# Two-layer attention and feed-forward network with top-two expert routing

A Trainium2 kernel in raw Bass, and a series of changes to it. Each change is traced through the code, then its result is given.

The kernel loops over four batches of 1024 tokens by 128 features, and each engine runs its own `Fori(0, B)` program. Inside a batch, after the first layer, a software pipeline of `CYCLES` = 67 steps interleaves attention scores, exponentials and value products with at most one side task per cycle, taken from the `SIDE` table and mostly computed in PSUM bank `SIDE_BANK`. TensorE does the matmuls and transposes, many of the matmuls as three products of high and low float parts; ScalarE does activations and exponentials, and VectorE does statistics, softmax pieces, scans and PSUM evacuation. GpSimd does SBUF elementwise work, and SyncE issues the DMAs. Inside the batch loop, ordering between engines comes almost entirely from `Signal` semaphores, whose target `at(b, k)` is `b * per + k + start`, with `own()` making VectorE wait for its own earlier `chain` steps.

## The inputs

The reference program's inputs, by name, type and shape:

~~~text
L0_attn_x: float32 [4, 1024, 128]
L0_attn_Wk: float32 [128, 128]
L0_attn_Wq: float32 [128, 128]
L0_attn_Wv: float32 [128, 128]
L0_attn_Wa: float32 [128, 128]
L0_attn_Wb: float32 [128, 128]
L0_ffn_w1_w: float32 [512, 128]
L0_ffn_w1_s: float32 [512]
L0_ffn_w2_w: float32 [512, 128]
L0_ffn_w2_s: float32 [512]
L0_ffn_h1_w: float32 [512, 512]
L0_ffn_h1_s: float32 [512]
L0_ffn_h2_w: float32 [512, 512]
L0_ffn_h2_s: float32 [512]
L0_ffn_w3_w: float32 [128, 512]
L0_ffn_w3_s: float32 [128]
L1_attn_Wq: float32 [128, 512]
L1_attn_bq: float32 [512]
L1_attn_Wk: float32 [128, 512]
L1_attn_bk: float32 [512]
L1_attn_Wv: float32 [128, 512]
L1_attn_bv: float32 [512]
L1_attn_Wo: float32 [512, 128]
L1_attn_bo: float32 [128]
L1_attn_alpha: float32 [8, 64]
L1_attn_aug_param: float32 [1, 8, 64]
L1_attn_ln_scale: float32 [128]
L1_attn_ln_bias: float32 [128]
L1_ffn_W_qkv: float32 [128, 384]
L1_ffn_b_qkv: float32 [384]
L1_ffn_W_gate: float32 [128, 8]
L1_ffn_b_gate: float32 [8]
L1_ffn_W_experts: float32 [8, 128, 128]
L1_ffn_b_experts: float32 [8, 128]
~~~

## The kernel

This version passes the check below. Parts that the changes do not touch are left out, as marked.

~~~python
from contextlib import ExitStack
import concourse.bass as bass
from concourse import mybir
ALU = mybir.AluOpType
ACT = mybir.ActivationFunctionType
F32 = mybir.dt.float32
F32R = mybir.dt.float32r
I32 = mybir.dt.int32
AX = mybir.AxisListType
P = 128
B, S, D = 4, 1024, 128
NT = S // P
CH = 512
NCH = S // CH
TPC = CH // P
HID = 512
KM = HID // P
H1, HD1 = 8, 64
HM, HDM = 16, 8
GH = 4
NG = HM // GH
E = 8
QUAD = 32
LN_EPS, LN1_EPS = 1e-5, 1e-6
SAFE = 40.0
EXA = 4
UNITS = NG * NT * GH
QUADS = NG * NCH * NT
LAG = 2
RING = 12
S_BANKS, S_FIRST = 6, 2
ACC_BANK, SIDE_BANK = 6, 7
L1_BANKS = ((0, 4), (0, 6))
MAX_BANKS, SC_BANKS = (2, 6), (2, 3, 6, 7)
H_BANKS = ((0, 1, 2, 3), (4, 5, 6, 7))
W3_BANKS, GT_BANKS = (0, 4), (1, 7)
PV_BANKS = (4, 5, 4, 5, 4, 5, 2, 3)
T_BANKS = (5, 6)
QK_BANKS = ((2, 3), (4, 5), (2, 3), (4, 5), (0, 1), (6, 7), (6, 7))
MQ_BANKS = (0, 1)
STK_BANKS = (6, 7, 6, 6)
NAT_LAST_BANK = 0
SIDE = {0: ("qk", 5), 1: ("qk", 6), 2: ("mv", 1), 3: ("q", 7), 4: ("mv", 2), 5: ("k", 7), 6: ("hs", 0), 7: ("hs", 1),
        8: ("ht", 0), 9: ("ht", 1), 11: ("nat", 0), 12: ("v", 0), 13: ("v", 1), 14: ("v", 2), 15: ("s", 0), 16: ("cT", 0),
        17: ("s", 1), 18: ("eb", 0), 19: ("nat", 1), 20: ("v", 3), 21: ("s", 2), 22: ("eb", 1), 23: ("v", 4), 24: ("s", 3),
        25: ("v", 5), 26: ("s", 4), 27: ("nat", 2), 28: ("v", 6), 29: ("s", 5), 30: ("v", 7), 31: ("s", 6), 32: ("ex", 0),
        33: ("s", 7), 34: ("ex", 1), 35: ("nat", 3), 36: ("o", 0), 37: ("o", 1), 38: ("o", 2), 39: ("o", 3), 40: ("ex", 2),
        41: ("ex", 3), 42: ("ex", 4), 43: ("nat", 4), 44: ("o", 4), 45: ("o", 5), 46: ("o", 6), 47: ("o", 7), 48: ("ex", 5),
        49: ("ex", 6), 50: ("ex", 7), 51: ("nat", 5), 52: ("ex", 8), 53: ("ex", 9), 54: ("ex", 10), 55: ("ex", 11),
        56: ("ex", 12), 57: ("ex", 13), 58: ("ex", 14), 59: ("nat", 6), 60: ("ex", 15), 61: ("xT", 0), 62: ("xT", 1),
        63: ("r", 0), 64: ("r", 1), 66: ("nat", 7)}
CYCLES = QUADS + LAG + 1
X_STATS_AT, X_NORM_AT = 37, 49
GATE_AT, TOP_AT, HEAD_EXP_AT = 10, 12, 10
O_NORM_AT = 48
_W1, _H1, _H2, _W3 = (0, 1), (2, 3, 4, 5), (6, 7, 8, 9), (10,)
W_BLOCKS = _W1 + _W1 + _H1 + _H1 + _H2 + _W3 + _H2 + _W3
COL = {}
_at = 0
for _name, _n in (("w1s", KM), ("w2s", KM), ("h1s", KM), ("h2s", KM), ("w3s", 1), ("bq", KM), ("bk", KM),
                  ("bv", KM), ("aug", KM), ("alpha", KM), ("mbq", 1), ("mbk", 1), ("row24", 1)):
    COL[_name] = _at
    _at += _n
NCOL = _at
CI, CO, CHD, CBM, CSEL, CMASK = 0, 128, 256, 288, 304, 816
NCST = 816 + NT * E
FW1, FW2, FH1, FH2, FW3 = 0, HID, 2 * HID, 2 * HID + KM * HID, 2 * HID + 2 * KM * HID
NFW = FW3 + KM * D
FW_PART = 2 * NFW // 3
FW_HALVES = (slice(0, FW_PART), slice(FW_PART, NFW))
LQ, LK, LV, LM, LG, LE = 0, HID, 2 * HID, 3 * HID, 3 * HID + 3 * D, 3 * HID + 3 * D + E
NLW = LE + E * D
class Signal:
    def __init__(self, ctx, nc, name, per, start=0):
        self.sem, self.per, self.name, self.given = ctx.enter_context(nc.semaphore(name)), per, name, 0
        self.start = start
    def at(self, b, k):
        return b * self.per + k + self.start
    def check(self):
        assert self.given == self.per, (self.name, self.given, self.per)
def build_program(nc, x, fw, lw, aw, wo, cst, cols, rows, bexp, out):
    with ExitStack() as ctx:
        def sb(name, shape, dt=F32):
            return ctx.enter_context(nc.sbuf_tensor(name, shape, dt))
        def sem(name):
            return ctx.enter_context(nc.semaphore(name))
        def sig(name, per=1, start=0):
            return Signal(ctx, nc, name, per, start)
# ... lines 89 to 102 left out
        iflag = sb("iflag", [P, 2], I32)
        ident, ones = cst_sb[:, CI:CI + P], cst_sb[:, CO:CO + P]
        xres = sb("xres", [P, NT, D])
        xnext = sb("xnext", [P, NT, D])
# ... lines 107 to 127 left out
        def hidden(buf, part, kk):
            if buf < 2:
                return hid[:, buf, part, kk, :]
            return spl[:, 2 * part + kk // 2, (kk % 2) * CH:(kk % 2 + 1) * CH]
# ... lines 132 to 150 left out
        ps = ctx.enter_context(nc.psum_tensor("ps", [P, 8, CH], F32))
# ... lines 152 to 197 left out
        stored = sig("stored", 32, 1)
        def col(name, k=0):
            return cols_sb[:, COL[name] + k:COL[name] + k + 1]
        def up(signal, ins, n=1):
            signal.given += n
            return ins.then_inc(signal.sem, n)
# ... lines 204 to 216 left out
        def var_terms(tiles):
            tl = slice(tiles[0], tiles[-1] + 1)
            return lnw[:, 2, tl], lnw[:, 3, tl]
# ... lines 220 to 222 left out
        def _(sp):
            def load_x(i):
                return sp.dma_start(xnext[:, :, :], x[bass.ds(i, 1)].rearrange("o (t p) d -> p (o t) d", p=P))
# ... lines 226 to 248 left out
            with sp.Fori(0, B) as b:
# ... lines 250 to 257 left out
                for j, which, first in ((1, 0, True), (1, 1, False), (0, 0, True), (0, 1, False)):
                    dst = (q_st, k_st)[j]
                    reps = ((0, 2), (1,))[which] if j == 0 else ((0, 1), (2,))[which]
                    if j == 1:
                        sp.wait_ge(kfill_ok.sem, kfill_ok.at(b, NG - 1))
                    else:
                        sp.wait_ge(qfill_ok.sem, qfill_ok.at(b, NG - 1))
                    if first:
                        sp.wait_ge(mq_hi.sem, mq_hi.at(b, 4))
# ... lines 267 to 284 left out
        def _(v):
            n = [0]
            def done(ins, mark=None):
                ins.then_inc(setup_v, 1)
                n[0] += 1
                if mark:
                    marks[mark] = n[0]
            def so_far():
                v.wait_ge(setup_v, n[0])
# ... lines 294 to 346 left out
            with v.Fori(0, B) as b:
                k = [0]
                def step(ins):
                    k[0] += 1
                    up(chain, ins)
                def own(but=0):
                    v.wait_ge(chain.sem, chain.at(b, k[0] - but))
# ... lines 354 to 360 left out
                def split_rest(lo, hi, bank, c, sig_mm, n_mm, sig_hi, sig_lo):
                    v.wait_ge(sig_hi.sem, sig_hi.at(b, n_mm))
                    up(sig_lo, v.tensor_tensor(lo[:, c * CH:(c + 1) * CH], ps[:, bank, :],
                                               hi[:, c * CH:(c + 1) * CH].bitcast(F32), ALU.subtract))
                def split_hidden(n_, buf, m):
                    src = act32[n_ % 3]
                    up(hid_hi, v.tensor_copy(hidden(buf, 0, m), src))
                    v.wait_ge(hid_hi.sem, hid_hi.at(b, n_ + 1))
                    up(hid_lo, v.tensor_tensor(hidden(buf, 1, m), src, hidden(buf, 0, m).bitcast(F32), ALU.subtract))
# ... lines 370 to 378 left out
                def row_maximum(t):
                    v.wait_ge(max_mm.sem, max_mm.at(b, t + 1))
                    bank = MAX_BANKS[t % 2]
                    up(row_max, v.tensor_reduce(mx[:, t:t + 1], ps[:, bank:bank + 2, :], AX.XY, ALU.max))
# ... lines 383 to 387 left out
                def act_units(first, first_hid, buf):
                    for m in range(KM):
                        v.wait_ge(h_act.sem, h_act.at(b, first + m + 1))
                        split_hidden(first_hid + m, buf, m)
# ... lines 392 to 417 left out
                def block_stats(c):
                    tiles = range(c * TPC, (c + 1) * TPC)
                    layer_norm_stats(v, step, own, xres, tiles, mean, LN_EPS)
                    up(var_ok, v.tensor_tensor(var[:, tiles[0]:tiles[-1] + 1], *var_terms(tiles), ALU.add))
                def block_normalise(c):
                    v.wait_ge(rstd_ok.sem, rstd_ok.at(b, c + 1))
                    up(ln_ok, normalise(xres, xnv, range(c * TPC, (c + 1) * TPC)))
                def product(u, bank):
                    c, m = u // KM, u % KM
                    v.wait_ge(qk_mm.sem, qk_mm.at(b, 2 * u + 2))
                    v.wait_ge(q_copy.sem, q_copy.at(b, u + 1))
                    up(prod_ok, v.scalar_tensor_tensor(prods[u], ps[:, bank, :], col("bk", m),
                                                       qz[:, m, c * CH:(c + 1) * CH], ALU.add, ALU.mult))
                def mq_rest(i):
                    c, j = i // 2, 1 - i % 2
                    v.wait_ge(mq_hi.sem, mq_hi.at(b, i + 1))
                    up(mq_lo, v.scalar_tensor_tensor(spl[:, 2 * j + 1, c * CH:(c + 1) * CH], ps[:, MQ_BANKS[i % 2], :],
                                                     col(("mbq", "mbk")[j]), spl[:, 2 * j, c * CH:(c + 1) * CH].bitcast(F32),
                                                     ALU.add, ALU.subtract))
                def mq_maximum(i):
                    c, j = i // 2, 1 - i % 2
                    v.wait_ge(mq_hi.sem, mq_hi.at(b, i + 1))
                    step(v.tensor_reduce(qk_max[:, 2 * j + c:2 * j + c + 1], spl[:, 2 * j, c * CH:(c + 1) * CH].bitcast(F32),
                                         AX.X, ALU.max, apply_absolute_value=True))
# ... lines 442 to 501 left out
                with v.If(need_max > 0):
                    for gt in range(NG * NT):
                        g4, t = gt // NT, gt % NT
                        for g in range(GH):
                            n_ = gt * GH + g
# ... lines 507 to 509 left out
                            v.tensor_reduce(mbuf[:, QUAD * g + 3 * HDM:QUAD * g + 3 * HDM + 1],
                                            ps[:, (0 if n_ % 2 == 0 else 2):(2 if n_ % 2 == 0 else 4), :],
                                            AX.XY, ALU.max, negate=True).then_inc(gen_mx.sem, 1)
                        v.wait_ge(gen_T.sem, gen_T.at(b, gt + 1))
                        qs = q_st[:, g4, t * P:(t + 1) * P]
                        v.tensor_tensor(qs, qs.bitcast(F32), ps[:, 4 + gt % 2, 0:P], ALU.add).then_inc(gen_add.sem, 1)
                with v.Else():
                    v.sem_inc(gen_mx.sem, gen_mx.per)
                    v.sem_inc(gen_add.sem, gen_add.per)
                gen_mx.given, gen_add.given = gen_mx.per, gen_add.per
                def softmax8_shift(src, top, shifted, signal):
                    step(v.tensor_reduce(sm[:, top, 0:NT], src, AX.X, ALU.max))
                    own()
                    up(signal, v.tensor_tensor(w3d(shifted), src, over_e(top), ALU.subtract))
                def softmax8_divide(exp_done, of, to):
                    v.wait_ge(exp_done.sem, exp_done.at(b, 1))
                    step(v.tensor_reduce(sm[:, 3, 0:NT], w3d(of), AX.X, ALU.add))
                    own()
                    step(v.reciprocal(sm[:, 4, 0:NT], sm[:, 3, 0:NT]))
                    own()
                    return v.tensor_tensor(to, w3d(of), over_e(4), ALU.mult)
                def head_logits(c):
                    v.wait_ge(hs_mm.sem, hs_mm.at(b, c + 1))
                    up(head_in, v.tensor_copy(sm[:, 6, c * TPC * H1:(c + 1) * TPC * H1].rearrange("p (t m j) -> p t m j", t=TPC, m=KM),
                                              ps[:, SIDE_BANK, :].rearrange("p (t m q) -> p t m q", t=TPC, m=KM)[:, :, :, 0:P // HD1]))
                def top_two():
                    gate, left = w3d(6), sm[:, 8, :]
                    for r in range(2):
                        src = gate if r == 0 else w3d(8)
                        step(v.tensor_reduce(sm[:, 0, 0:NT], src, AX.X, ALU.max))
                        own()
                        step(v.tensor_tensor(w3d(1), src, over_e(0), ALU.is_ge))
                        own()
                        step(v.tensor_tensor_scan(sm[:, 3, :], cst_sb[:, CMASK:CMASK + NT * E], sm[:, 1, :], 0.0,
                                                  ALU.mult, ALU.add))
                        own()
                        step(v.scalar_tensor_tensor(sm[:, 9 + r, :], sm[:, 3, :], 1.0, sm[:, 1, :], ALU.is_equal, ALU.mult))
                        own()
                        if r == 0:
                            step(v.scalar_tensor_tensor(left, sm[:, 9, :], -4.0, sm[:, 6, :], ALU.mult, ALU.add))
                            own()
                    step(v.tensor_tensor(sm[:, 9, :], sm[:, 9, :], sm[:, 10, :], ALU.add))
                    own()
                    up(comb_ok, v.tensor_tensor(sm[:, 11, :], sm[:, 6, :], sm[:, 9, :], ALU.mult))
                def value_copy(u):
                    m = u // NCH
# ... lines 556 to 560 left out
                def states(u):
# ... lines 562 to 568 left out
                    init = 0.0 if c == 0 else v1[(u - 1) % 4][:, CH - 1:CH]
                    up(scan_ok, v.tensor_tensor_scan(chunk, decay[:, m:m + 1].broadcast_to([P, CH]), chunk, init, ALU.mult, ALU.add))
                def experts(i):
                    t, h = i // 2, i % 2
                    v.wait_ge(ex_mm.sem, ex_mm.at(b, i + 1))
                    if i == 0:
                        v.wait_ge(eb_ok.sem, eb_ok.at(b, 2))
                        v.wait_ge(comb_ok.sem, comb_ok.at(b, 1))
                    for q in range(E // 2):
                        e = h * (E // 2) + q
# ... lines 579 to 591 left out
                def copy_out(n_):
                    v.wait_ge(mp_mm.sem, mp_mm.at(b, (n_ + 1) * NT))
                    if n_ == 0:
                        v.wait_ge(hsT_mm.sem, hsT_mm.at(b, 2))
                    up(oT_ok, v.tensor_copy(oT[n_ % 2], ps[:, ACC_BANK, :]))
                def attention_out(n_):
                    g4, c = n_ // NCH, n_ % NCH
                    v.wait_ge(oN_mm.sem, oN_mm.at(b, n_ + 1))
                    oN = ps[:, NAT_LAST_BANK if n_ == 2 * NG - 1 else SIDE_BANK, :].rearrange("p (i n) -> p i n", n=QUAD)
                    step(v.reciprocal(rec, oN[:, :, HDM]))
                    own()
                    up(att_ok, v.tensor_tensor(
                        att[:, c * TPC:(c + 1) * TPC, g4 * GH * HDM:(g4 + 1) * GH * HDM].rearrange("p t (h n) -> p t h n", n=HDM),
                        oN[:, :, 0:HDM].rearrange("p (t h) n -> p t h n", h=GH),
                        rec.rearrange("p (t h) -> p t h", h=GH).unsqueeze(3).broadcast_to([P, TPC, GH, HDM]), ALU.mult))
                def out_bias(c):
                    v.wait_ge(z_ok.sem, z_ok.at(b, 8))
                    v.wait_ge(o_mm.sem, o_mm.at(b, c + 1))
                    up(o_ok, v.tensor_tensor(xnv[:, c * TPC:(c + 1) * TPC, :], ps[:, SIDE_BANK, :].rearrange("p (t d) -> p t d", d=D),
                                             rows_sb[:, 0:D].unsqueeze(1).broadcast_to([P, TPC, D]), ALU.add))
                    v.wait_ge(o_ok.sem, o_ok.at(b, c + 1))
                every = range(NT)
                for k_ in range(CYCLES):
# ... lines 615 to 641 left out
                        out_bias(i // TPC)
                        layer_norm_stats(v, step, own, xnv, range(i + 1 - TPC, i + 1), mean, LN1_EPS)
                        ins = v.tensor_tensor(var[:, i + 1 - TPC:i + 1], *var_terms(range(i + 1 - TPC, i + 1)), ALU.add)
                        up(var_ok, ins)
                    elif what == "ex":
                        experts(i)
                    elif what == "xT":
                        split_rest(xt_lo, xt_hi, SIDE_BANK, i, xT_mm, 3 + i, x_hi, x_lo)
                    elif what == "r":
                        v.wait_ge(z_ok.sem, z_ok.at(b, 8))
                        split_rest(spl[:, 1], spl[:, 0], SIDE_BANK, i, r_mm, i + 1, r_hi, r_lo)
                    if k_ == GATE_AT:
                        v.wait_ge(mv_ok.sem, mv_ok.at(b, 3))
                        own()
                        softmax8_shift(glog3, 5, 7, g_sub)
                    if k_ == TOP_AT:
                        up(attn_ok, softmax8_divide(hs_exp, 2, attn3))
                        own()
                        step(softmax8_divide(g_exp, 8, w3d(6)))
                        own()
                        top_two()
                    if k_ == X_STATS_AT:
                        v.wait_ge(x_in.sem, x_in.at(b, 32))
                        layer_norm_stats(v, step, own, xnext, every, mean1, LN_EPS)
                        up(var1_ok, v.tensor_tensor(var1, *var_terms(every), ALU.add))
                    if k_ == X_STATS_AT + 1:
                        v.wait_ge(rstd1_ok.sem, rstd1_ok.at(b, 2))
                        up(stats1_ok, v.scalar_tensor_tensor(shift1, mean1, -1.0, rstd1, ALU.mult, ALU.mult))
                    if O_NORM_AT <= k_ < O_NORM_AT + 4:
                        if k_ == O_NORM_AT:
                            v.wait_ge(rstd_ok.sem, rstd_ok.at(b, 4))
                        pair = range(2 * (k_ - O_NORM_AT), 2 * (k_ - O_NORM_AT) + 2)
                        ins = normalise(xnv, xnv, pair)
# ... lines 675 to 679 left out
        def _(g_):
            g_.memset(half, -0.5).then_inc(half_set, 1)
            g_.wait_ge(half_set, 1)
            g_.wait_ge(var1_ok.sem, 1)
            g_.tensor_tensor(rstd1, var1, half, ALU.pow).then_inc(rstd1_ok.sem, 1)
            bigf, h_ = big[:, :, :, :].rearrange("p a g n -> p (a g n)"), FW_HALVES[1]
            g_.wait_ge(fw_hi_ok, 2)
            g_.tensor_tensor(bigf[:, h_], bigf[:, h_], fw_sb[:, h_].bitcast(F32), ALU.subtract).then_inc(fw_dif, 1)
            g_.wait_ge(lw_hi_ok, 1)
            g_.tensor_tensor(lw_lo[:, :], wk[:, 0:NLW], lw_hi[:, :].bitcast(F32), ALU.subtract).then_inc(lw_ok, 1)
            with g_.Fori(0, B) as b:
                def inverse_root(c, n_):
                    tl = slice(c * TPC, (c + 1) * TPC)
                    g_.wait_ge(var_ok.sem, var_ok.at(b, n_))
                    up(rstd_ok, g_.tensor_tensor(rstd[:, tl], var[:, tl], half[:, tl], ALU.pow))
                for c in range(NCH):
                    inverse_root(c, c + 1)
                one24 = col("row24").broadcast_to([P, S])
                for g4 in range(1, NG):
                    g_.wait_ge(w3_mm.sem, w3_mm.at(b, 2))
                    up(kfill_ok, g_.tensor_tensor(k_st[:, g4, :], one24, one24, ALU.mult))
                for g4 in range(1, NG):
                    g_.wait_ge(bnd_ok.sem, bnd_ok.at(b, 1))
                    up(qfill_ok, g_.tensor_tensor(q_st[:, g4, :], bias_q[:, g4:g4 + 1].broadcast_to([P, S]), one24, ALU.mult))
                for u in range(NCH * KM):
                    m, c = u // NCH, u % NCH
                    sl = slice(c * CH, (c + 1) * CH)
                    g_.wait_ge(aug_ok.sem, aug_ok.at(b, u + 1))
                    g_.wait_ge(scan_ok.sem, scan_ok.at(b, u + 1))
                    up(qs_ok, g_.tensor_tensor(qz[:, m, sl], qz[:, m, sl], v1[u % 4], ALU.mult))
                    g_.wait_ge(qs_ok.sem, qs_ok.at(b, u + 1))
                    up(z_ok, g_.tensor_tensor(qz[:, m, sl], qz[:, m, sl], xn[:, (u % 2) * CH:(u % 2 + 1) * CH], ALU.add))
                g_.wait_ge(var1_ok.sem, var1_ok.at(b, 2))
                up(rstd1_ok, g_.tensor_tensor(rstd1, var1, half, ALU.pow))
                for c in range(NCH):
                    inverse_root(c, c + 3)
                g_.wait_ge(o_norm.sem, o_norm.at(b, 1))
                up(o_scaled, g_.tensor_tensor(xnv, xnv, rows_sb[:, D:2 * D].unsqueeze(1).broadcast_to([P, NT, D]), ALU.mult))
                g_.wait_ge(o_scaled.sem, o_scaled.at(b, 1))
                up(o_done, g_.tensor_tensor(xnv, xnv, rows_sb[:, 2 * D:3 * D].unsqueeze(1).broadcast_to([P, NT, D]), ALU.add))
                g_.wait_ge(ex_ok.sem, ex_ok.at(b, 2 * NT))
                up(msum_ok, g_.tensor_tensor(moe, moe, moe2, ALU.add))
                g_.wait_ge(msum_ok.sem, msum_ok.at(b, 1))
                for c in range(NCH):
                    tl = slice(c * TPC, (c + 1) * TPC)
                    g_.wait_ge(att_ok.sem, att_ok.at(b, 2 * NG - 1 + c))
                    up(sum_ok[c], g_.tensor_tensor(att[:, tl, :], att[:, tl, :], moe[:, tl, :], ALU.add))
                g_.wait_ge(o_done.sem, o_done.at(b, 1))
# ... lines 728 to 734 left out
        def _(a):
            def normalise_next(signal):
                for t in range(NT):
                    ins = a.activation(xn0[:, t, :], xnext[:, t, :], ACT.Identity, bias=shift1[:, t:t + 1],
                                       scale=rstd1[:, t:t + 1])
                ins.then_inc(signal, 1)
# ... lines 741 to 747 left out
            for c in range(NCH):
                a.wait_ge(xT_mm.sem, c + 1)
                a.activation(xt_hi[:, c * CH:(c + 1) * CH], ps[:, 4 + c, :], ACT.Copy).then_inc(x_hi.sem, 1)
            bigf = big[:, :, :, :].rearrange("p a g n -> p (a g n)")
            for i in range(2):
                a.wait_ge(fw_in[i], 16)
                a.activation(fw_sb[:, FW_HALVES[i]], bigf[:, FW_HALVES[i]], ACT.Copy).then_inc(fw_hi_ok, 1)
            a.wait_ge(lw_in, 16)
            a.activation(lw_hi[:, :], wk[:, 0:NLW], ACT.Copy).then_inc(lw_hi_ok, 1)
            for c in range(NCH):
                a.wait_ge(r_mm.sem, c + 1)
                a.activation(spl[:, 0, c * CH:(c + 1) * CH], ps[:, c, :], ACT.Copy).then_inc(r_hi.sem, 1)
            a.wait_ge(lw_ok, 1)
            a.wait_ge(wide_ok, 1)
            with a.Fori(0, B) as b:
                def split_head(hi, bank, c, sig_mm, n_mm, sig_hi):
                    a.wait_ge(sig_mm.sem, sig_mm.at(b, n_mm))
                    up(sig_hi, a.activation(hi[:, c * CH:(c + 1) * CH], ps[:, bank, :], ACT.Copy))
# ... lines 766 to 777 left out
                def gelu_units(first, first_hid, name, banks):
                    for m in range(KM):
                        n_ = first_hid + m
                        a.wait_ge(h_mm.sem, h_mm.at(b, first + m + 1))
                        a.wait_ge(hid_lo.sem, hid_lo.at(b, n_ - 2))
                        up(h_act, a.activation(act32[n_ % 3], ps[:, banks[m], :], ACT.Gelu, scale=col(name, m)))
                def silu_g(c):
                    a.wait_ge(w3_mm.sem, w3_mm.at(b, c + 1))
                    up(w3_act, a.activation(gT[:, c * CH:(c + 1) * CH], ps[:, W3_BANKS[c], :], ACT.Silu, scale=col("w3s")))
                a.wait_ge(msum_ok.sem, msum_ok.at(b, 0))
                silu_units(0)
# ... lines 789 to 801 left out
                def q_unit(u, bank):
                    c, m = u // KM, u % KM
                    if u == 0:
                        a.wait_ge(fin_ok.sem, fin_ok.at(b, 0))
                        a.wait_ge(stored.sem, stored.at(b, 0))
                    a.wait_ge(qk_mm.sem, qk_mm.at(b, 2 * u + 1))
                    up(q_copy, a.activation(qz[:, m, c * CH:(c + 1) * CH], ps[:, bank, :], ACT.Identity, bias=col("bq", m)))
                def mq_head(i):
                    c, j = i // 2, 1 - i % 2
                    a.wait_ge(mq_mm.sem, mq_mm.at(b, i + 1))
                    up(mq_hi, a.activation(spl[:, 2 * j, c * CH:(c + 1) * CH], ps[:, MQ_BANKS[i % 2], :], ACT.Identity,
                                           bias=col(("mbq", "mbk")[j])))
                def stacked(i):
                    c, j = i // 2, 1 - i % 2
                    a.wait_ge(stk_mm.sem, stk_mm.at(b, i + 1))
                    dst, src = (q_st, k_st)[j][:, 0, c * CH:(c + 1) * CH], ps[:, STK_BANKS[i], :]
                    if j == 0:
                        a.wait_ge(bnd_ok.sem, bnd_ok.at(b, 1))
                        up(stk_ok, a.activation(dst, src, ACT.Identity, bias=bias_q[:, 0:1]))
                    else:
                        up(stk_ok, a.activation(dst, src, ACT.Identity, bias=col("row24")))
                def augment(u):
                    m, c = u // NCH, u % NCH
                    if u == 0:
                        a.wait_ge(hs_mm.sem, hs_mm.at(b, 2))
                    if u >= 2:
                        a.wait_ge(z_ok.sem, z_ok.at(b, u - 1))
                    up(aug_ok, a.activation(xn[:, (u % 2) * CH:(u % 2 + 1) * CH], qz[:, m, c * CH:(c + 1) * CH], ACT.Tanh,
                                            scale=half_aug[:, m:m + 1]))
                mq_head(0)
                mq_head(1)
                q_unit(0, QK_BANKS[0][0])
                q_unit(1, QK_BANKS[1][0])
                split_head(xt_hi, T_BANKS[1], 1, xT_mm, 2, x_hi)
                mq_head(2)
                mq_head(3)
                q_unit(2, QK_BANKS[2][0])
                stacked(0)
                a.activation(mrow2[:, 0:1], ones[:, 0:1], ACT.Exp)
                q_unit(3, QK_BANKS[3][0])
                stacked(1)
                stacked(2)
                q_unit(4, QK_BANKS[4][0])
                stacked(3)
                for k_ in range(CYCLES):
                    for e_ in range(2 * k_, 2 * k_ + 2) if k_ < QUADS else ():
                        a.wait_ge(ms_mm.sem, ms_mm.at(b, e_ + 1))
                        if 2 * e_ >= RING:
                            a.wait_ge(mp_mm.sem, mp_mm.at(b, (2 * e_ - RING) // GH + 1))
# ... lines 851 to 856 left out
                    elif what == "q":
                        q_unit(i, SIDE_BANK)
                    elif what == "hs":
                        a.wait_ge(hsT_mm.sem, hsT_mm.at(b, i + 1))
                        up(hsT_in, a.activation(xn[:, i * CH:(i + 1) * CH], ps[:, SIDE_BANK, :], ACT.Copy))
                    elif what == "s":
                        augment(i)
                    elif what == "xT":
                        split_head(xt_hi, SIDE_BANK, i, xT_mm, 3 + i, x_hi)
                    elif what == "r":
                        a.wait_ge(z_ok.sem, z_ok.at(b, 8))
                        split_head(spl[:, 0], SIDE_BANK, i, r_mm, 1 + i, r_hi)
                    if k_ == HEAD_EXP_AT:
                        a.wait_ge(hs_sub.sem, hs_sub.at(b, 1))
                        up(hs_exp, a.activation(sm[:, 2, :], sm[:, 1, :], ACT.Exp, scale=HD1 ** -0.5))
                    if k_ == HEAD_EXP_AT + 1:
                        a.wait_ge(g_sub.sem, g_sub.at(b, 1))
                        up(g_exp, a.activation(sm[:, 8, :], sm[:, 7, :], ACT.Exp))
                    if X_NORM_AT <= k_ < X_NORM_AT + NT:
                        t = k_ - X_NORM_AT
                        if t == 0:
                            a.wait_ge(stats1_ok.sem, stats1_ok.at(b, 2))
                            a.wait_ge(o_mm.sem, o_mm.at(b, 2))
                        ins = a.activation(xn0[:, t, :], xnext[:, t, :], ACT.Identity, bias=shift1[:, t:t + 1],
                                           scale=rstd1[:, t:t + 1])
                        if t == NT - 1:
                            up(xn0_ok, ins)
                for c in range(NCH):
                    a.wait_ge(sum_ok[c].sem, sum_ok[c].at(b, 1))
                    up(g2_ok, a.activation(qz[:, c // NCH, c * CH:(c + 1) * CH], big[:, 1, 2, c * CH:(c + 1) * CH], ACT.Silu))
        @block.tensor
        def _(t_):
            def mm(out_, lhsT, rhs, start, stop, **kw):
                return t_.matmul(out_, lhsT, rhs, start=start, stop=stop, **kw)
            def split3(out_, l_hi, l_lo, r_hi_, r_lo_, start=True, stop=True):
                mm(out_, l_hi, r_hi_, start, False)
                mm(out_, l_hi, r_lo_, False, False)
                return mm(out_, l_lo, r_hi_, False, stop)
            def with_high(out_, l_hi, l_lo, r_hi_):
                mm(out_, l_hi, r_hi_, True, False)
                mm(out_, l_lo, r_hi_, False, False)
            def full2(out_, w, r_hi_, r_lo_, start=True, stop=True):
                mm(out_, w, r_hi_.bitcast(F32), start, False)
                return mm(out_, w, r_lo_.bitcast(F32), False, stop)
            def transposes(src, bank, c):
                for i in range(TPC):
                    ins = t_.transpose(ps[:, bank, i * P:(i + 1) * P], src[:, c * TPC + i, :], ident)
                ins.then_inc(xT_mm.sem, 1)
            t_.wait_ge(aw_in, 16)
            waT, wkk, wq, wv, wbT = (xn[:, i * D:(i + 1) * D] for i in range(5))
            mm(ps[:, 0, 0:D], waT, wkk, True, True).then_inc(setup_p, 1)
            mm(ps[:, 1, D:2 * D], wv, wbT, True, True)
            t_.wait_ge(setup_v, marks["Wa Wk"])
            mm(ps[:, 1, 0:D], wq, xn[:, 5 * D:6 * D], True, True).then_inc(setup_p, 1)
            t_.wait_ge(small_in, 48)
            t_.wait_ge(xn0_ok.sem, 1)
# ... lines 913 to 919 left out
            t_.wait_ge(setup_v, marks["flags"])
            mm(ps[:, 2, 0:1], ones, flags[:, 0:1], True, True).then_inc(setup_p, 1)
            t_.wait_ge(wide_ok, 1)
            mm(ps[:, 3, 0:1], ones, flags[:, 0:1], True, True)
            t_.wait_ge(setup_v, marks["half Wo"])
            for m in range(KM):
                ins = mm(ps[:, 0, 0:D], ones, wo_sb[:, m * D:(m + 1) * D], m == 0, m == KM - 1)
            ins.then_inc(setup_p, 1)
            wide = t_.value_load(iflag[0:1, 0:1], min_val=0, max_val=1)
            with t_.Fori(0, B) as b:
                def xT(c):
                    return xt_hi[:, c * CH:(c + 1) * CH], xt_lo[:, c * CH:(c + 1) * CH]
                def tok(t):
                    return xt_hi[:, t * P:(t + 1) * P], xt_lo[:, t * P:(t + 1) * P]
                def lwp(at, n=P):
                    return lw_hi[:, at:at + n], lw_lo[:, at:at + n]
# ... lines 936 to 953 left out
                def block_wait(n_):
                    s_ = wblk_in[n_ % 2]
                    t_.wait_ge(s_.sem, s_.at(b, 16 * (n_ // 2 + 1)))
# ... lines 957 to 994 left out
                def score_products(n_):
                    h, jt = n_ // NT, n_ % NT
                    sl = slice(h * CH, (h + 1) * CH)
                    split3(ps[:, SC_BANKS[n_ % 4], :], *tok(jt), spl[:, 0, sl], spl[:, 1, sl], True, False)
# ... lines 999 to 1024 left out
                def g_transposes(c):
                    t_.wait_ge(w3_act.sem, w3_act.at(b, c + 1))
                    for i in range(TPC):
                        ins = t_.transpose(ps[:, GT_BANKS[c], i * P:(i + 1) * P], gT[:, c * CH + i * P:c * CH + (i + 1) * P], ident)
                    ins.then_inc(gnat_mm.sem, 1)
# ... lines 1030 to 1078 left out
                def qk_unit(u):
                    c, m = u // KM, u % KM
                    for bank, base in zip(QK_BANKS[u], (LQ, LK)):
                        up(qk_mm, split3(ps[:, bank, :], *lwp(base + m * P), *xT(c)))
# ... lines 1083 to 1088 left out
                def values_unit(i):
                    for t in range(3 * i, min(3 * i + 3, NT)):
                        at = (t % 3) * (D + E)
                        ins = split3(ps[:, SIDE_BANK, at:at + D + E], *tok(t), *lwp(LM + 2 * D, D + E))
                    up(mv_mm, ins)
# ... lines 1094 to 1146 left out
                gen_mm.given, gen_T.given = gen_mm.per, gen_T.per
                t_.wait_ge(gen_add.sem, gen_add.at(b, NG * NT))
                def m_scores(k_):
                    g4, c, jt = k_ // (NCH * NT), k_ // NT % NCH, k_ % NT
# ... lines 1151 to 1156 left out
                    elif k_ % (NCH * NT) == 0:
                        t_.wait_ge(stk_in[g4 - 1].sem, stk_in[g4 - 1].at(b, stk_in[g4 - 1].per))
                    if k_ >= 1:
                        t_.wait_ge(ms_exp.sem, ms_exp.at(b, 2 * k_ - 1))
# ... lines 1161 to 1182 left out
                def side_free(k_):
                    at = max(n_ for n_ in SIDE if n_ < k_)
                    what, i = SIDE[at]
                    if what == "ht":
                        t_.wait_ge(head_in.sem, head_in.at(b, 2))
                    elif what == "nat":
                        t_.wait_ge(att_ok.sem, att_ok.at(b, i + 1))
                    elif what == "v":
                        t_.wait_ge(v_copy.sem, v_copy.at(b, i + 1))
                    elif what == "s":
                        t_.wait_ge(u1_ok.sem, u1_ok.at(b, i + 1))
                    elif what == "cT":
                        t_.wait_ge(cT_ok.sem, cT_ok.at(b, 1))
                    elif what == "eb":
                        t_.wait_ge(eb_ok.sem, eb_ok.at(b, i + 1))
                    elif what == "o":
                        t_.wait_ge(o_ok.sem, o_ok.at(b, i // TPC + 1))
                    elif what == "ex":
                        t_.wait_ge(ex_ok.sem, ex_ok.at(b, i + 1))
                    elif what == "xT":
                        t_.wait_ge(x_lo.sem, x_lo.at(b, 3 + i))
                    elif what == "r":
                        t_.wait_ge(r_lo.sem, r_lo.at(b, i + 1))
                for k_ in range(CYCLES):
# ... lines 1207 to 1217 left out
                    elif what == "q":
                        c, m = i // KM, i % KM
                        t_.wait_ge(mv_ok.sem, mv_ok.at(b, 2))
                        up(qk_mm, split3(side, *lwp(LQ + m * P), *xT(c)))
                    elif what == "k":
                        c, m = i // KM, i % KM
                        t_.wait_ge(mv_ok.sem, mv_ok.at(b, 3))
                        up(qk_mm, split3(side, *lwp(LK + m * P), *xT(c)))
                    elif what == "mv":
                        if i == 1:
# ... lines 1228 to 1231 left out
                    elif what == "hs":
# ... lines 1233 to 1235 left out
                        for m in range(KM):
                            ins = mm(ps[QUAD * m:QUAD * (m + 1), SIDE_BANK, :], cst_sb[:, CHD:CHD + QUAD], prods[i * KM + m], True, True)
                        up(hsT_mm, ins)
                    elif what == "ht":
                        t_.wait_ge(hsT_in.sem, hsT_in.at(b, 2))
                        if i:
                            t_.wait_ge(head_in.sem, head_in.at(b, i))
                        for q in range(TPC):
                            ins = t_.transpose(side[:, q * P:(q + 1) * P], xn[:, (i * TPC + q) * P:(i * TPC + q + 1) * P], ident)
                        up(hs_mm, ins)
                    elif what == "nat":
                        side_free(k_)
                        t_.wait_ge(oT_ok.sem, oT_ok.at(b, i + 1))
                        bank = NAT_LAST_BANK if i == 2 * NG - 1 else SIDE_BANK
                        for q in range(TPC):
                            ins = t_.transpose(ps[:, bank, q * P:(q + 1) * P], oT[i % 2][:, q * P:(q + 1) * P], ident)
                        up(oN_mm, ins)
                    elif what == "v":
                        side_free(k_)
                        m, c = i // NCH, i % NCH
                        up(v_mm, split3(side, *lwp(LV + m * P), *xT(c)))
                    elif what == "s":
                        side_free(k_)
                        m, c = i // NCH, i % NCH
                        if i == 0:
                            t_.wait_ge(attn_ok.sem, attn_ok.at(b, 1))
                        for q in range(TPC):
                            for j in range(P // HD1):
                                w = attn3[:, c * TPC + q, 2 * m + j:2 * m + j + 1].broadcast_to([P, HD1])
                                ins = mm(ps[HD1 * j:HD1 * (j + 1), SIDE_BANK, q * P:(q + 1) * P], w, ident, True, True)
                        up(bc_mm, ins)
                    elif what == "cT":
                        side_free(k_)
                        t_.wait_ge(comb_ok.sem, comb_ok.at(b, 1))
                        mm(side[:, 0:1], ones, ones[:, 0:1], True, True)
                        up(cT_mm, t_.transpose(ps[0:NT * E, SIDE_BANK, 0:P], sm[:, 11, :], ident))
                    elif what == "eb":
                        side_free(k_)
                        if i == 0:
                            t_.wait_ge(cT_ok.sem, cT_ok.at(b, 1))
                            t_.wait_ge(bexp_in, 16 * NT)
                        up(eb_mm, mm(side, ct[:, :], bexp_sb[:, i * CH:(i + 1) * CH], True, True))
                    elif what == "o":
                        c, q = i // TPC, i % TPC
                        if q == 0:
                            side_free(k_)
                            t_.wait_ge(z_ok.sem, z_ok.at(b, 7 + c))
                        for m in range(KM):
                            ins = mm(side[:, q * D:(q + 1) * D], qz[:, m, c * CH + q * P:c * CH + (q + 1) * P],
                                     wo_sb[:, m * D:(m + 1) * D], m == 0, m == KM - 1)
                        if q == TPC - 1:
                            up(o_mm, ins)
                    elif what == "ex":
                        side_free(k_)
                        up(ex_mm, split3(side, *tok(i // 2), *lwp(LE + i % 2 * CH, CH)))
                    elif what == "xT":
                        side_free(k_)
                        t_.wait_ge(xn0_ok.sem, xn0_ok.at(b, 2))
                        for q in range(TPC):
                            ins = t_.transpose(side[:, q * P:(q + 1) * P], xn0[:, i * TPC + q, :], ident)
                        up(xT_mm, ins)
                    elif what == "r":
                        t_.wait_ge(x_lo.sem, x_lo.at(b, 4))
                        if i:
                            t_.wait_ge(r_lo.sem, r_lo.at(b, i))
                        up(r_mm, split3(side, gh_hi[:, 0:D], gh_lo[:, 0:D], *xT(i)))
                xT_mm.given = xT_mm.per
        for s_ in [o for o in list(locals().values()) if isinstance(o, Signal)]:
            s_.check()
def kernel(**inputs):
# ... lines 1306 to 1309 left out
    def blocks(wT):
        k_, n_ = wT.shape
        return np.ascontiguousarray(wT.reshape(k_ // P, P, n_).transpose(1, 0, 2)).reshape(P, -1)
    def column(vec):
        return np.ascontiguousarray(vec.reshape(-1, P).T)
# ... lines 1315 to 1317 left out
    aw = np.concatenate([i["L0_attn_Wa"].T, i["L0_attn_Wk"], i["L0_attn_Wq"], i["L0_attn_Wv"], i["L0_attn_Wb"].T], 1)
    row24 = np.zeros((P, 1), np.float32)
    row24[3 * HDM::QUAD] = 1.0
    b_qkv = i["L1_ffn_b_qkv"]
    cols = np.concatenate(
        [column(i["L0_ffn_" + n]) for n in ("w1_s", "w2_s", "h1_s", "h2_s", "w3_s")]
        + [column(i["L1_attn_" + n]) for n in ("bq", "bk", "bv")]
        + [column(i["L1_attn_aug_param"]), column(i["L1_attn_alpha"])]
        + [column(b_qkv[0:D]), column(b_qkv[D:2 * D]), row24], 1)
    rows = np.concatenate([i["L1_attn_bo"], i["L1_attn_ln_scale"], i["L1_attn_ln_bias"], b_qkv[2 * D:], i["L1_ffn_b_gate"]])
    rows = np.ascontiguousarray(np.broadcast_to(rows[None, :], (P, rows.shape[0])))
# ... lines 1329 to 1348 left out
    args = [nc.dram_tensor(n, a.shape, mybir.dt.from_np(a.dtype), kind="ExternalInput").ap() for n, a in arrays.items()]
    args.append(nc.dram_tensor("out_0", (B, S, D), F32, kind="ExternalOutput").ap())
# ... lines 1351 to 1354 left out
~~~

## The check

Each version is built for the chip and then run in the instruction-level simulator with its race detector on. The run must end, and the outputs must be finite and agree with the reference within bounds. A version can fail by a data race (a PSUM bank conflict among them), a semaphore race, a deadlock, NaN or inf, wrong values, a read of memory that it has not written, or a refusal by the build. The simulator fills memory that was never written with NaN and refuses most reads of bytes that still belong to an earlier tile.

## Change 1, to the kernel above

~~~diff
--- before.py
+++ after.py
@@ -50,7 +50,7 @@
         56: ("ex", 12), 57: ("ex", 13), 58: ("ex", 14), 59: ("nat", 6), 60: ("ex", 15), 61: ("xT", 0), 62: ("xT", 1),
         63: ("r", 0), 64: ("r", 1), 66: ("nat", 7)}
 CYCLES = QUADS + LAG + 1
-X_STATS_AT, X_NORM_AT = 37, 49
+X_STATS_AT, X_NORM_AT = 37, 44
 GATE_AT, TOP_AT, HEAD_EXP_AT = 10, 12, 10
 O_NORM_AT = 48
 _W1, _H1, _H2, _W3 = (0, 1), (2, 3, 4, 5), (6, 7, 8, 9), (10,)
~~~

The change lowers `X_NORM_AT` from 49 to 44, so ScalarE starts normalising `xnext` into `xn0` five cycles earlier, with the same waits before its first tile. Two things are to be checked: whether `stats1_ok.at(b, 2)` is given without needing work that ScalarE does after cycle 44, and whether TensorE can reach `o_mm.at(b, 2)` without any `ms_exp` that ScalarE gives after that wait.

VectorE takes the statistics of `xnext` at cycle 37 and gives `stats1_ok` at cycle 38, after `rstd1_ok.at(b, 2)`. GpSimd writes `rstd1` after its eight-unit `qs_ok` loop, whose last `aug_ok` count, 8, comes from `augment(7)`, the `("s", 7)` step at key 33. The ScalarE work behind these waits lies before cycle 44, so `stats1_ok` does not hold ScalarE.

`o_mm` rises only `if q == TPC - 1`, so twice a batch: at `("o", 3)`, key 39, and at `("o", 7)`, key 47. ScalarE handles two `e_` at the head of each cycle, so cycles 0 to 44 account for 90 exponentials, and the 91st is `e_` = 90 in cycle 45. TensorE's `m_scores(46)` waits for `ms_exp` at `2 * k_ - 1` = 91, and it comes before key 47 in TensorE's program.

The circle is closed. ScalarE stands in cycle 44 for the second `o_mm`; TensorE cannot reach it without the 91st `ms_exp`; that exponential lies behind ScalarE's wait. VectorE stops too, in `out_bias(1)`, on the same `o_mm` count.

Verdict: it deadlocks.

Result: the version deadlocked.

~~~text
DeadlockException: Deadlock detected!
simulate(): machine quiescent with 22 timeline(s) still parked — deadlock:
  core 0 I-1899: parked on SemWait { wait: SyncWait { sync_type: semaphore, id: 177, ant_name: Some("o_mm"), wait_mode: sem_ge_reg, wait_value: None, wait_reg: Some("DVE_tmp_741") }, receive_overhead_ns: 7 }
  core 0 I-1901: parked on DeviceAcquire { device: Engine { engine: DVE, component: WAIT_STAGE }, role: OTHER, parts: DeviceParts { mask: 65535, mode: 0 } }
  core 0 I-1902: parked on DeviceAcquire { device: Engine { engine: DVE, component: WAIT_STAGE }, role: OTHER, parts: DeviceParts { mask: 65535, mode: 0 } }
  core 0 I-1903: parked on DeviceAcquire { device: Engine { engine: DVE, component: WAIT_STAGE }, role: OTHER, parts: DeviceParts { mask: 65535, mode: 0 } }
[cut]
~~~

## Change 2, to the kernel above

~~~diff
--- before.py
+++ after.py
@@ -51,7 +51,7 @@
         63: ("r", 0), 64: ("r", 1), 66: ("nat", 7)}
 CYCLES = QUADS + LAG + 1
 X_STATS_AT, X_NORM_AT = 37, 49
-GATE_AT, TOP_AT, HEAD_EXP_AT = 10, 12, 10
+GATE_AT, GATE_EXP_AT, TOP_AT, HEAD_EXP_AT, HEAD_AT = 4, 5, 6, 10, 12
 O_NORM_AT = 48
 _W1, _H1, _H2, _W3 = (0, 1), (2, 3, 4, 5), (6, 7, 8, 9), (10,)
 W_BLOCKS = _W1 + _W1 + _H1 + _H1 + _H2 + _W3 + _H2 + _W3
@@ -529,6 +529,7 @@
                     own()
                     return v.tensor_tensor(to, w3d(of), over_e(4), ALU.mult)
                 def head_logits(c):
+                    v.wait_ge(comb_ok.sem, comb_ok.at(b, 1))
                     v.wait_ge(hs_mm.sem, hs_mm.at(b, c + 1))
                     up(head_in, v.tensor_copy(sm[:, 6, c * TPC * H1:(c + 1) * TPC * H1].rearrange("p (t m j) -> p t m j", t=TPC, m=KM),
                                               ps[:, SIDE_BANK, :].rearrange("p (t m q) -> p t m q", t=TPC, m=KM)[:, :, :, 0:P // HD1]))
@@ -654,9 +655,9 @@
                         v.wait_ge(mv_ok.sem, mv_ok.at(b, 3))
                         own()
                         softmax8_shift(glog3, 5, 7, g_sub)
+                    if k_ == HEAD_AT:
+                        up(attn_ok, softmax8_divide(hs_exp, 2, attn3))
                     if k_ == TOP_AT:
-                        up(attn_ok, softmax8_divide(hs_exp, 2, attn3))
-                        own()
                         step(softmax8_divide(g_exp, 8, w3d(6)))
                         own()
                         top_two()
@@ -695,9 +696,6 @@
                 for c in range(NCH):
                     inverse_root(c, c + 1)
                 one24 = col("row24").broadcast_to([P, S])
-                for g4 in range(1, NG):
-                    g_.wait_ge(w3_mm.sem, w3_mm.at(b, 2))
-                    up(kfill_ok, g_.tensor_tensor(k_st[:, g4, :], one24, one24, ALU.mult))
                 for g4 in range(1, NG):
                     g_.wait_ge(bnd_ok.sem, bnd_ok.at(b, 1))
                     up(qfill_ok, g_.tensor_tensor(q_st[:, g4, :], bias_q[:, g4:g4 + 1].broadcast_to([P, S]), one24, ALU.mult))
@@ -832,6 +830,9 @@
                 mq_head(1)
                 q_unit(0, QK_BANKS[0][0])
                 q_unit(1, QK_BANKS[1][0])
+                for g4 in range(1, NG):
+                    a.wait_ge(w3_mm.sem, w3_mm.at(b, 2))
+                    up(kfill_ok, a.activation(k_st[:, g4, :], col("row24").broadcast_to([P, S]), ACT.Copy))
                 split_head(xt_hi, T_BANKS[1], 1, xT_mm, 2, x_hi)
                 mq_head(2)
                 mq_head(3)
@@ -869,7 +870,7 @@
                     if k_ == HEAD_EXP_AT:
                         a.wait_ge(hs_sub.sem, hs_sub.at(b, 1))
                         up(hs_exp, a.activation(sm[:, 2, :], sm[:, 1, :], ACT.Exp, scale=HD1 ** -0.5))
-                    if k_ == HEAD_EXP_AT + 1:
+                    if k_ == GATE_EXP_AT:
                         a.wait_ge(g_sub.sem, g_sub.at(b, 1))
                         up(g_exp, a.activation(sm[:, 8, :], sm[:, 7, :], ACT.Exp))
                     if X_NORM_AT <= k_ < X_NORM_AT + NT:
~~~

The change moves the gate softmax and `top_two` ahead of the head softmax, makes `head_logits` wait on `comb_ok`, and moves the `k_st` fill from GpSimd to ScalarE. Two things are to be checked: whether every `sm` slot shared by both chains is fully read before its next write, and whether ScalarE's `kfill_ok` writes store the same `row24` values, ordered against all other accesses of `k_st`.

`top_two` ends with a multiply that reads slots 6 and 9 and gives `comb_ok` instead of a `chain` count. The next writer of slot 6 is `head_logits`, fed by the `ht` steps at keys 8 and 9. Its new `comb_ok` wait names an instruction issued at `TOP_AT` = 6, so it can be met, and it puts that read before the write. `g_sub` is given at cycle 4 and awaited at cycle 5, and `g_exp` is given at cycle 5 and awaited at cycle 6. The other gate readers of slots 0, 1, 3 and 4 are `step`s followed by `own()`, so they have ended before the head chain writes. The last reader of slot 4 gives `attn_ok`; TensorE awaits it at key 15, and VectorE awaits `o_mm` from key 47 before the next batch. ScalarE waits for `hs_sub` before it gives `hs_exp`, and VectorE waits for `hs_exp` at `HEAD_AT`, so the reads of the head's shift and exponential have ended by then too.

`row24` is 1.0 on partitions 24, 56, 88, 120 and 0 elsewhere, so its square and its `ACT.Copy` are equal. The fill keeps `w3_mm.at(b, 2)`, which follows the previous batch's score matmuls; the Trainium skill's TensorE page says matmuls complete in program order. It writes groups 1 to 3, while `stacked` writes group 0. Its three counts meet SyncE's `kfill_ok.at(b, NG - 1)` before the DMAs, and TensorE enters those groups through `stk_in`.

Verdict: it passes the check.

Result: the version passed the check.

## Change 3, to the kernel above

~~~diff
--- before.py
+++ after.py
@@ -1267,7 +1267,6 @@
                     elif what == "cT":
                         side_free(k_)
                         t_.wait_ge(comb_ok.sem, comb_ok.at(b, 1))
-                        mm(side[:, 0:1], ones, ones[:, 0:1], True, True)
                         up(cT_mm, t_.transpose(ps[0:NT * E, SIDE_BANK, 0:P], sm[:, 11, :], ident))
                     elif what == "eb":
                         side_free(k_)
~~~

The change removes the one-column matmul of `ones` into `side[:, 0:1]` that came before the transpose of `sm[:, 11, :]` in the `cT` step. Two things are to be checked: whether the transpose alone writes every element of `SIDE_BANK` that is read before `cT_ok`, and whether each later group in `SIDE_BANK` is right without the written-bits that the matmul cleared or set.

`side_free(16)` finds `("s", 0)` at key 15 and waits for `u1_ok`; the `comb_ok` wait then orders the write of `sm[:, 11, :]`. That slot is 128 by 64, so the transpose fills partitions 0 to 63, columns 0 to 127, which are all 64 combine rows. The removed matmul stored 128.0 in column 0 alone. On partitions 0 to 63 the transpose replaced it, and partitions 64 to 127 hold no combine weight. Nothing in the bank is unwritten either: the four `q` and two `j` of `("s", 0)` cover 512 columns on 128 partitions.

The Trainium skill's PSUM page says a starting matmul clears the bits of the whole bank in the quadrants it writes. On partitions 0 to 63 the last one before the transpose is `q` = 3 of `("s", 0)`, which sets only columns 384 to 511. Columns 0 to 127 are therefore clear, and the transpose overwrites whatever its own flag.

At key 17, `side_free` waits for `cT_ok`, and `("s", 1)` issues every matmul with `True, True` on both halves. `eb` passes `True, True` and `split3` defaults to `start=True`, so these groups clear the bits themselves.

Verdict: it passes the check.

Result: the version passed the check.
